# A change to a kernel

A Trainium2 kernel in raw Bass. Each change is traced through the code before it is run; then its result is given, and at the end why.

## The inputs

The reference program's inputs, by name, type and shape:

~~~text
x: float32 [16, 64, 256]
ctx_2048: float32 [16, 64, 256]
g_xattn: float32 [1]
g_ffn: float32 [1]
L0_xattn_gamma: float32 []
L0_ffn_w_gate: float32 [1024, 256]
L0_ffn_w_up: float32 [1024, 256]
L0_ffn_w_down: float32 [256, 1024]
L0_ffn_ln_weight: float32 [1024]
~~~

## The kernel

This version passes the check below. Parts that the changes do not touch are left out, as marked.

~~~python
import concourse.bass as bass
from concourse import mybir
from contextlib import ExitStack
F32 = mybir.dt.float32
BF16 = mybir.dt.bfloat16
ALU = mybir.AluOpType
ACT = mybir.ActivationFunctionType
AX = mybir.AxisListType
P = 128
UNITS, ROWS, COLS = 16, 64, 256
TILES, DH = 8, 8
INNER = 1024
KC, IC = COLS // P, INNER // P
PER = UNITS
# ... lines 15 to 21 left out
KROWS = 9 * DH
PAIRS = TILES // 2 - 1
DMA = 16
STACKS = 3
VBUFS = 3
LAG = 18
# ... lines 28 to 52 stand in the diff
def unit_of(n):
    t, r, a, g = place(n)
    return 8 * r + 2 * g + a
def ring_order():
    order = []
    for n in range(STEPS):
        if n < TOTAL:
            order.append(("max", n))
        if n - TURN in ENDS:
# ... lines 62 to 69 stand in the diff
                order += [("low", t), ("high", t)] if item == "turn_h" and t >= LATE else [(item, t)]
        for h in range(2):
            t = due(f"gu{h}", n)
            if t is not None:
                order += [("gate", (t, h)), ("up", (t, h))]
    return order
RING = ring_order()
# ... lines 77 to 79 left out
def build(nc, xh_d, kh_d, vt_d, gx_d, gf_d, gamma_d, wg_d, wu_d, wd_d, lnw_d, scr_q, scr_k, scr_o, scr_i, out_d):
    ctx = ExitStack()
    with ctx:
        def sb(name, shape, dt):
            return ctx.enter_context(nc.sbuf_tensor(name, shape, dt))
        def ps(name, shape, dt):
            return ctx.enter_context(nc.psum_tensor(name, shape, dt))
        def sem(name):
            return ctx.enter_context(nc.semaphore(name))
        xh = sb("xh", [P, TILES, COLS], F32)
        kh = sb("kh", [P, TILES, COLS], F32)
        qf = sb("qf", [P, TILES, COLS], F32)
        rq = sb("rq", [P, 2, COLS], F32)
        rk = sb("rk", [P, 2, COLS], F32)
        qp = sb("qp", [P, TILES, 3, COLS], BF16)
        kp = sb("kp", [P, TILES, 3, COLS], BF16)
        qs = sb("qs", [P, STACKS, SPAN], BF16)
        ks = sb("ks", [P, STACKS, SPAN], BF16)
# ... lines 98 to 106 stand in the diff
        inv = sb("inv", [P, 2, COLS // DH], F32)
        invt = sb("invt", [P, 2, COLS], F32)
        stats = sb("stats", [P, TILES, 6], F32)
        mv = sb("mv", [P, TILES, 2], F32)
        ve = sb("ve", [P, TILES], F32)
        rs = sb("rs", [P, TILES], F32)
        mhalf = sb("mhalf", [P, TILES], F32)
# ... lines 114 to 120 stand in the diff
        wf = sb("wf", [P, 3, 2 * INNER], F32)
        wt = sb("wt", [P, 3, 2 * INNER], BF16)
        wgt = wt[:, 0, :].rearrange("p (c n) -> p c n", c=KC)
        wut = wt[:, 1, :].rearrange("p (c n) -> p c n", c=KC)
# ... lines 125 to 154 left out
        w_in = [sem(f"w_in{n}") for n in range(3)]
        pool_step = sem("pool_step"); dve_step = sem("dve_step")
        k_ones = sem("k_ones"); q_zero = sem("q_zero"); consts = sem("consts")
        q_stat = sem("q_stat"); q_mean = sem("q_mean"); q_rstd = sem("q_rstd"); q_normed = sem("q_normed")
        q1_cast = sem("q1_cast"); q1_left = sem("q1_left"); q2_cast = sem("q2_cast"); q3_done = sem("q3_done")
        k1_cast = sem("k1_cast"); k1_left = sem("k1_left"); k2_cast = sem("k2_cast"); k3_done = sem("k3_done")
        q_out = [sem(f"q_out{n}") for n in range(TILES)]
        k_out = [sem(f"k_out{n}") for n in range(TILES)]
# ... lines 163 to 177 stand in the diff
        a_stat = sem("a_stat"); a_mean = sem("a_mean"); a_normed = sem("a_normed"); a_max = sem("a_max")
        a_scaled = sem("a_scaled"); a_round = sem("a_round"); x_int = sem("x_int")
        a_var = sem("a_var"); a_rstd = sem("a_rstd"); a_clip = sem("a_clip"); a_scale = sem("a_scale")
        x_turned = sem("x_turned"); x_copied = sem("x_copied")
        gu_done = sem("gu_done"); tanh_done = sem("tanh_done"); z_half = sem("z_half"); z_done = sem("z_done")
        squared = sem("squared"); y_done = sem("y_done"); y_max = sem("y_max")
        y_scaled = sem("y_scaled"); y_int = sem("y_int")
# ... lines 185 to 190 left out
        def bank(kind, at):
            return sr[SLOT[kind, at] % BANKS]
        def halves_of(kind, at):
            return bank(kind, at)[:, :].bitcast(BF16).rearrange("p (c n) -> p c n", n=P)
        def shifts_in(h):
            return DMA * sum(1 if hi - lo == 8 else 2 for lo, hi in GROUPS[h % 2:h + 1:2])
        def group_rows(h):
            lo, hi = GROUPS[h]
            return 2 * (hi - lo)
        @block.sync
        def _(sp):
# ... lines 202 to 234 left out
            def parts_to_dram(pair):
                sp.wait_ge(k2_cast, 3 + pair)
                sp.wait_ge(k3_done, 3 + pair)
                for t in (2 + 2 * pair, 3 + 2 * pair):
                    k_to_dram(t)
                sp.wait_ge(q2_cast, 3 + pair)
                sp.wait_ge(q3_done, 3 + pair)
                for t in (2 + 2 * pair, 3 + 2 * pair):
                    q_to_dram(t)
            def shift_rows(h):
# ... lines 245 to 251 stand in the diff
                else:
# ... lines 253 to 263 stand in the diff
                src = scr_o[t]
                sp.dma_start(den[:, t % 2, :], bass.AP(src.tensor, src.offset + DH * COLS, [
                    [COLS // DH, DH], [2 * DH * COLS, UNITS], [1, COLS // DH]])).then_inc(den_in[t % 2], DMA)
                sp.dma_start(num[:, t % 2, :], bass.AP(src.tensor, src.offset, [
                    [COLS, DH], [2 * DH * COLS, UNITS], [1, COLS]])).then_inc(num_in[t % 2], DMA)
            def inv_to_dram(t):
                sp.wait_ge(inverted, t + 1)
# ... lines 271 to 281 left out
            def load_pair(pair):
                load_xk(2 + 2 * pair, 4 + 2 * pair, 2 + pair)
# ... lines 284 to 302 left out
            sp.wait_ge(q2_cast, 2)
            sp.wait_ge(q3_done, 2)
            q_to_dram(1)
            load_keys(0, HALF, SPAN, stack_in[0])
# ... lines 307 to 336 stand in the diff
                    store(t)
            for par in range(2):
                sp.wait_ge(o_out[par], DMA * TILES // 2)
        @block.gpsimd
        def _(pool):
            steps = [0]
            def step(ins):
                steps[0] += 1
                ins.then_inc(pool_step, 1)
                pool.wait_ge(pool_step, steps[0])
# ... lines 347 to 353 left out
            def split_pair(pair):
                two = slice(2 + 2 * pair, 4 + 2 * pair)
                q = qf[:, two, :].rearrange("p t n -> p (t n)")
                k = kh[:, two, :].rearrange("p t n -> p (t n)")
                rstd_q(two.start, two.stop)
                step(nc.gpsimd.tensor_scalar(nm[:, two], mv[:, two, 0], -1.0, None, ALU.mult))
                pool.wait_ge(q_rstd, two.stop)
                for t in range(two.start, two.stop):
                    nc.gpsimd.tensor_scalar(qf[:, t, :], xh[:, t, :], nm[:, t:t + 1], rs[:, t:t + 1],
                                            ALU.add, ALU.mult).then_inc(q_normed, 1)
                pool.wait_ge(k1_cast, 3 + pair)
                nc.gpsimd.tensor_tensor(k, k, high_half(k), ALU.subtract).then_inc(k1_left, 1)
                pool.wait_ge(q1_cast, 3 + pair)
                pool.wait_ge(q_normed, two.stop)
                nc.gpsimd.tensor_tensor(q, q, high_half(q), ALU.subtract).then_inc(q1_left, 1)
                pool.wait_ge(k1_left, 3 + pair)
                nc.gpsimd.tensor_tensor(kp[:, two, 2, :], kh[:, two, :],
                                        high_half(k).rearrange("p (t n) -> p t n", n=COLS), ALU.subtract).then_inc(k3_done, 1)
                pool.wait_ge(q1_left, 3 + pair)
                nc.gpsimd.tensor_tensor(qp[:, two, 2, :], qf[:, two, :],
                                        high_half(q).rearrange("p (t n) -> p t n", n=COLS), ALU.subtract).then_inc(q3_done, 1)
            def clear_values(buf):
                step(nc.gpsimd.memset(vw[:, buf, :, :, :, :], 0.0))
                for a in range(2):
                    step(nc.gpsimd.memset(vw[:, buf, a, :, :, 16 * a + 8:16 * a + 16], 1.0))
            step(nc.gpsimd.memset(mhalf[:, :], -0.5))
            step(nc.gpsimd.memset(mone[:, :], -1.0))
            ones_rows(0)
            rstd_q(0, 1)
            pool.wait_ge(q_rstd, 1)
# ... lines 384 to 415 stand in the diff
                nc.gpsimd.tensor_tensor(num[:, t % 2, :], num[:, t % 2, :], invt[:, t % 2, :], ALU.mult).then_inc(att_done, 1)
                pool.wait_ge(att_done, t + 1)
                nc.gpsimd.tensor_tensor(xh[:, t, :], xh[:, t, :], num[:, t % 2, :], ALU.add).then_inc(finished, 1)
            def col(v, t):
# ... lines 420 to 434 left out
            def scale_x(t):
# ... lines 436 to 444 left out
            def weigh(t):
# ... lines 446 to 449 left out
            def scale_y(t):
# ... lines 451 to 459 left out
                nc.gpsimd.tensor_scalar(y[:, t % 2, :], y[:, t % 2, :], col(sh, t), ROUND, ALU.mult, ALU.add).then_inc(y_scaled, 1)
                nc.gpsimd.tensor_scalar(col(osc, t), col(ah, t), cd[:, 0:1], None, ALU.mult).then_inc(y_step, 1)
            def rstd_y(t):
                pool.wait_ge(y_var, t - LATE + 1)
                nc.gpsimd.tensor_tensor(col(rh, t), col(vh, t), mhalf[:, 0:1], ALU.pow).then_inc(y_rstd, 1)
            def cut_weight(n):
                pool.wait_ge(w_rounded, n + 1)
# ... lines 467 to 480 stand in the diff
                t = due("norm", n)
                if t is not None:
                    if t < LATE_NORM:
                        norm_x(t)
# ... lines 485 to 502 left out
        def _(act):
# ... lines 504 to 516 left out
            first = scr_q[0].rearrange("a d u c -> (a d) (u c)")
# ... lines 518 to 520 left out
            def key_pair(pair, part, done):
                two = slice(2 + 2 * pair, 4 + 2 * pair)
                k = kh[:, two, :].rearrange("p t n -> p (t n)")
                cast(kp[:, two, part, :], high_half(k).rearrange("p (t n) -> p t n", n=COLS), done)
            def query_pair(pair, part, done):
                two = slice(2 + 2 * pair, 4 + 2 * pair)
# ... lines 527 to 532 left out
            def load_weight(n):
                chunks = (KC, KC, IC)[n]
                act.dma_start(wf[:, n, :].rearrange("p (c n) -> p c n", c=chunks), w_v[n]).then_inc(w_in[n], DMA)
            def first_parts(pair):
                act.wait_ge(k_in[2 + pair], DMA)
                key_pair(pair, 0, k1_cast)
                act.wait_ge(q_normed, 4 + 2 * pair)
                query_pair(pair, 0, q1_cast)
            def second_parts(pair):
                act.wait_ge(k1_left, 3 + pair)
                key_pair(pair, 1, k2_cast)
                act.wait_ge(q1_left, 3 + pair)
                query_pair(pair, 1, q2_cast)
            def exp(m):
# ... lines 547 to 549 left out
                act.wait_ge(scored, m + 1)
                nc.scalar.activation(pr[:, b % PR_BUFS, m % 4, :], bank("score", m)[:, :], ACT.Exp,
                                     scale=float(DH) ** -0.5).then_inc(exp_done, 1)
            def cast_maxima(h):
# ... lines 554 to 565 stand in the diff
                nc.scalar.activation(wt[:, n, :], wf[:, n, :], ACT.Abs, accum_out=wsum[:, n:n + 1]).then_inc(w_abs, 1)
            def round_weight(n):
                act.wait_ge(w_stat, 2)
                nc.scalar.activation(wf[:, n, :], wf[:, n, :], ACT.Copy, scale=winv[:, n:n + 1], bias=ROUND).then_inc(w_rounded, 1)
            def int_x(t):
# ... lines 571 to 579 left out
            def tanh_gate(t, h):
                act.wait_ge(gu_done, 2 * t + h + 1)
                act.wait_ge(a_scaled, 2 * t + 1)
                if t >= 1:
                    act.wait_ge(z_done, 2 * (t - 1) + h + 1)
                if t == 0 and h == 0:
                    act.wait_ge(k3_done, 3)
                nc.scalar.activation(th[:, h, :], bank("gate", (t, h))[:, :], ACT.Tanh, scale=ghs[:, t:t + 1]).then_inc(tanh_done, 1)
# ... lines 588 to 596 left out
            def square(t):
# ... lines 598 to 601 left out
            def int_y(t):
# ... lines 603 to 611 left out
            def int_low(t):
# ... lines 613 to 616 left out
                else:
                    act.wait_ge(h_turned, LATE)
                nc.scalar.activation(yi[:, 0:512], y[:, t % 2, 0:512], ACT.Copy, bias=-ROUND).then_inc(yi_low, 1)
            def copy_low(t):
                act.wait_ge(low_turned, t - LATE + 1)
# ... lines 622 to 629 stand in the diff
                t = due("copy_h", n)
                if t is not None:
                    if t < LATE:
# ... lines 633 to 652 stand in the diff
                        copy_sums(t, r)
                t = due("int_x", n)
# ... lines 655 to 663 stand in the diff
                t = due("square", n)
                if t is not None:
                    square(t)
                t = due("int_y", n)
                if t is not None:
                    if t < LATE:
                        int_y(t)
# ... lines 671 to 673 left out
        def _(dve):
# ... lines 675 to 680 left out
            def split_q(t):
                dve.wait_ge(q_rstd, t + 1)
                nc.vector.tensor_scalar(qf[:, t, :], xh[:, t, :], mv[:, t, 0:1], rs[:, t:t + 1],
                                        ALU.subtract, ALU.mult).then_inc(q_normed, 1)
                dve.wait_ge(q_normed, t + 1)
                nc.vector.tensor_tensor(rq[:, t, :], qf[:, t, :], high_half(qf[:, t, :]), ALU.subtract).then_inc(q1_left, 1)
                dve.wait_ge(q1_left, t + 1)
                nc.vector.tensor_tensor(qp[:, t, 2, :], rq[:, t, :], high_half(rq[:, t, :]), ALU.subtract).then_inc(q3_done, 1)
            def split_k(t):
                nc.vector.tensor_tensor(rk[:, t, :], kh[:, t, :], high_half(kh[:, t, :]), ALU.subtract).then_inc(k1_left, 1)
# ... lines 691 to 696 stand in the diff
            split_k(0)
            dve.wait_ge(x_in[1], DMA)
            mean_q(1)
            split_q(0)
# ... lines 701 to 704 left out
            def mean_pair(pair):
                dve.wait_ge(x_in[2 + pair], DMA)
                for t in (2 + 2 * pair, 3 + 2 * pair):
                    mean_q(t)
            mean_pair(0)
            zero_rows(2)
            def gate_values():
                dve.wait_ge(tanhed, 1)
                nc.vector.tensor_scalar(cx[:, :], tg[:, 0:1], gates[:, 2:3], None, ALU.mult).then_inc(gated, 1)
            def reduce(n):
# ... lines 715 to 735 stand in the diff
                    dve.wait_ge(inv_out[t % 2], DMA * (t // 2))
                nc.vector.reciprocal(inv[:, t % 2, :], den[:, t % 2, :]).then_inc(inverted, 1)
            def weigh_means():
                dve.wait_ge(w_summed, 1)
                nc.vector.tensor_scalar(wmean[:, :], bank("weights", 0)[:, 0:3], 1.0 / (COLS * INNER), CLIP_EPS, ALU.mult, ALU.max).then_inc(w_stat, 1)
                dve.wait_ge(w_stat, 1)
                nc.vector.reciprocal(winv[:, :], wmean[:, :]).then_inc(w_stat, 1)
# ... lines 743 to 751 left out
            def max_x(t):
# ... lines 753 to 759 left out
            def late_scale_x(t):
                i = t - LATE_NORM
                dve.wait_ge(a_rstd, i + 1)
                nc.vector.tensor_scalar(xn[:, t % 2, :], xh[:, t, :], mv2[:, t, 0:1], rs2[:, t:t + 1],
                                        ALU.subtract, ALU.mult).then_inc(a_normed, 1)
                max_x(t)
                dve.wait_ge(a_max, t + 1)
                nc.vector.tensor_scalar(ams[:, t:t + 1], am[:, t:t + 1], CLIP_EPS, 1.0 / QMAX, ALU.max, ALU.mult).then_inc(a_clip, 1)
                dve.wait_ge(a_clip, i + 1)
                nc.vector.reciprocal(asc[:, t:t + 1], ams[:, t:t + 1]).then_inc(a_scale, 1)
                dve.wait_ge(a_scale, i + 1)
# ... lines 771 to 779 stand in the diff
                gate, up = bank("gate", (t, h)), bank("up", (t, h))
                half = slice(h * 512, (h + 1) * 512)
                dve.wait_ge(tanh_done, 2 * t + h + 1)
                nc.vector.scalar_tensor_tensor(out=th[:, h, :], in0=th[:, h, :], scalar=1.0, in1=gate[:, :],
                                               op0=ALU.add, op1=ALU.mult).then_inc(z_half, 1)
# ... lines 785 to 810 left out
            def step(ins):
                steps[0] += 1
                ins.then_inc(y_step, 1)
                dve.wait_ge(y_step, steps[0])
# ... lines 815 to 846 left out
            def max_y(t):
# ... lines 848 to 850 left out
            def result(t):
                dve.wait_ge(down_done, t + 1)
                if t >= 2:
                    dve.wait_ge(o_out[t % 2], DMA * (t // 2))
                dve.wait_ge(y_step, min(t + 1, LATE) if t < LATE else LATE + 7 * (t - LATE + 1))
                nc.vector.scalar_tensor_tensor(out=ot[:, t % 2, :], in0=bank("down", t)[:, 0:COLS], scalar=osc[:, t:t + 1], in1=xh[:, t, :],
                                               op0=ALU.mult, op1=ALU.add).then_inc(o_ready, 1)
# ... lines 858 to 873 stand in the diff
                    late_attention(t)
                t = due("mean", n)
                if t is not None:
                    mean_x(t)
                    if t >= LATE_NORM:
# ... lines 879 to 911 left out
        def _(pe):
            def ring_free(who):
                i = SLOT[who] - BANKS
                if i >= 0:
                    kind, at = RING[i]
                    if kind == "max":
                        pe.wait_ge(max_taken, at + 1)
                    elif kind == "gate":
                        pe.wait_ge(z_half, 2 * at[0] + at[1] + 1)
                    elif kind == "up":
                        pe.wait_ge(z_done, 2 * at[0] + at[1] + 1)
                    elif kind == "weights":
                        pe.wait_ge(w_stat, 1)
# ... lines 925 to 931 stand in the diff
                        pe.wait_ge(h_copied, at + 1)
                    elif kind == "low":
# ... lines 934 to 939 stand in the diff
                t, u = n // PER, unit_of(n)
                if n == 0:
                    pe.wait_ge(early_in, 4 * DMA)
                elif n == PER // 2 or (n % PER == 0):
                    pe.wait_ge(stack_in[t % STACKS], DMA * (4 + 5 * (t // STACKS)))
                ring_free(("max", n))
                for c in range(KC):
                    at = u * COLS + c * P
                    mm = nc.tensor.matmul(bank("max", n)[:, c * COLS:(c + 1) * COLS], qs[:, t % STACKS, at:at + P],
# ... lines 949 to 959 stand in the diff
                    pe.wait_ge(shift_in[h % 2], shifts_in(h))
                ring_free(("score", m))
                for c in range(KC):
                    at = u * COLS + c * P
                    mm = nc.tensor.matmul(bank("score", m)[:, c * COLS:(c + 1) * COLS], ks[:, t % STACKS, at:at + P],
                                          qs[:, t % STACKS, u * COLS:(u + 1) * COLS], start=True, stop=True)
                mm.then_inc(scored, 1)
            def values(b, c):
                t, r, a, _ = place(4 * b)
                pe.wait_ge(exp_done, 4 * b + 4)
                if b % 4 == 0 and c == 0:
                    pe.wait_ge(v_filled, 2 * t + 2)
                if a == 0 and c == 0:
                    pe.wait_ge(o_copied, 2 * t + r)
                for g in range(4):
                    mm = nc.tensor.matmul(ob[32 * g:32 * g + 32, r, :], vw[:, t % VBUFS, a, c, 4 * r + g, :],
                                          pr[:, b % PR_BUFS, g, c * COLS:(c + 1) * COLS],
                                          start=(a == 0 and c == 0), stop=(a == 1 and c == KC - 1))
                mm.then_inc(pv_done, 1)
            def sum_weights():
# ... lines 980 to 985 stand in the diff
                for c in range(KC):
                    mm = nc.tensor.transpose(halves_of("turn_x", t)[:, c, :], xi[:, c * P:(c + 1) * P], identb[:, :])
                mm.then_inc(x_turned, 1)
            def gate_up(t, h):
# ... lines 990 to 994 left out
                for kind, w in (("gate", wgt), ("up", wut)):
                    ring_free((kind, (t, h)))
                    for c in range(KC):
                        mm = nc.tensor.matmul(bank(kind, (t, h))[:, :], xt[:, c, :], w[:, c, h * 512:(h + 1) * 512],
                                              start=(c == 0), stop=(c == KC - 1))
                mm.then_inc(gu_done, 1)
            def turn_h(t):
                pe.wait_ge(y_int, t + 1)
                ring_free(("turn_h", t))
                for c in range(IC):
                    mm = nc.tensor.transpose(halves_of("turn_h", t)[:, c, :], yi[:, c * P:(c + 1) * P], identb[:, :])
                mm.then_inc(h_turned, 1)
            def turn_half(t, kind, ready, done):
                first = 0 if kind == "low" else IC // 2
                pe.wait_ge(ready, t - LATE + 1)
                ring_free((kind, t))
                for c in range(IC // 2):
                    at = (first + c) * P
                    mm = nc.tensor.transpose(halves_of(kind, t)[:, c, :], yi[:, at:at + P], identb[:, :])
                mm.then_inc(done, 1)
            def down(t):
# ... lines 1016 to 1018 left out
                for c in range(IC):
# ... lines 1020 to 1025 left out
                    mm = nc.tensor.matmul(bank("down", t)[:, 0:COLS], ht[:, c, :], wdt[:, c, :], start=(c == 0), stop=(c == IC - 1))
                mm.then_inc(down_done, 1)
            pe.wait_ge(consts, 1)
            for n in range(STEPS):
# ... lines 1030 to 1035 left out
                for c in range(KC):
                    b, rest = divmod(n - LAG - 6 - c, 4)
                    if rest == 0 and b % 2 == 0 and b < TOTAL // 4 and b >= 0:
                        values(b, c)
# ... lines 1040 to 1048 stand in the diff
                t = due("turn_x", n)
                if t is not None:
                    turn_x(t)
                t = due("turn_h", n)
                if t is not None:
                    if t < LATE:
# ... lines 1055 to 1086 left out
               nc.dram_tensor("scr_o", (TILES, 2, P, COLS), F32, kind="Internal").ap(),
# ... lines 1088 to 1092 left out
~~~

## The check

Each version is built for the chip and then run in the instruction-level simulator with its race detector on. The run must end, and the outputs must be finite and agree with the reference within bounds. A version can fail by a data race, a semaphore race, a deadlock, NaN or inf, wrong values, a read of memory that it has not written, or a refusal by the build. The simulator fills memory that was never written with NaN and refuses most reads of bytes that still belong to an earlier tile.

## Change 1, to the kernel above

~~~diff
--- before.py
+++ after.py
@@ -28,25 +28,70 @@
 PR_BUFS = 3
 LATE, LATE_NORM = 4, 5
 BANKS = 7
-TURN = 3
+TURNED = TILES - 1
+CAST = 3
+CUT = 3
+SHIFT = 4
+TURN = 2
+PAD = 16
+SMALL = PAD + 2 * 8 + PAD + 2 * 4
 EDGES = [0, 4] + list(range(8, TOTAL - 7, 8)) + [TOTAL - 4, TOTAL]
 GROUPS = list(zip(EDGES[:-1], EDGES[1:]))
 GROUP_OF = [next(h for h, (lo, hi) in enumerate(GROUPS) if lo <= n < hi) for n in range(TOTAL)]
 ENDS = {hi: h for h, (lo, hi) in enumerate(GROUPS)}
-SUMS_AT = {"copy0": 30, "copy1": 38, "sums": 39, "tokens": 42, "invert": 44, "inv_out": 45, "inv_in": 47, "attention": 50}
-NORM_AT = {"mean": 53, "var": 54, "norm": 55, "max_x": 57, "scale_x": 58, "int_x": 60, "turn_x": 61, "copy_x": 62}
-FF_AT = {"gu0": 64, "tanh0": 65, "z0": 66, "gu1": 68, "tanh1": 69, "z1": 70, "weigh": 71, "square": 72, "max_y": 75,
-         "scale_y": 76, "int_y": 80, "turn_h": 85, "copy_h": 86, "down": 91, "result": 92}
-LATE_NORM_AT = {"mean": 53, "norm": 55, "int_x": 57, "turn_x": 59, "copy_x": 60}
-LATE_FF_AT = {"gu0": 64, "tanh0": 65, "z0": 66, "gu1": 66, "tanh1": 67, "sq0": 67, "z1": 68, "sq1": 69, "rms": 71,
-              "scale_y": 74, "int_y": 76, "turn_h": 82, "copy_h": 83, "down": 85, "result": 87}
-STEPS = PER * TILES + 90
+AT = {
+    "copy0": [30, 46, 62, 78, 94, 110, 126, 142],
+    "copy1": [38, 54, 70, 86, 102, 118, 134, 150],
+    "sums0": [31, 47, 63, 79, 95, 111, 127, None],
+    "sums1": [39, 55, 71, 87, 103, 119, 135, None],
+    "tokens": [41, 57, 73, 89, 105, 121, 137, None],
+    "invert": [44, 60, 76, 92, 108, 124, 140, None],
+    "inv_out": [45, 61, 77, 93, 109, 125, 141, None],
+    "inv_in": [47, 63, 79, 95, 111, 127, 143, None],
+    "turn_sums": [None, None, None, None, None, None, None, 151],
+    "attention": [50, 66, 82, 98, 114, 130, 146, 153],
+    "mean": [53, 69, 85, 101, 117, 133, 149, 165],
+    "var": [54, 70, 86, 102, 118, None, None, None],
+    "norm": [55, 71, 87, 103, 119, 135, 151, 167],
+    "max_x": [57, 73, 89, 105, 121, None, None, None],
+    "scale_x": [58, 74, 90, 106, 122, None, None, None],
+    "int_x": [60, 76, 92, 108, 124, 137, 153, 169],
+    "turn_x": [61, 77, 93, 109, 125, 139, 155, 171],
+    "copy_x": [62, 78, 94, 110, 126, 140, 156, 172],
+    "gu0": [64, 80, 96, 112, 128, 144, 160, 176],
+    "tanh0": [65, 81, 97, 113, 129, 145, 161, 177],
+    "z0": [66, 82, 98, 114, 130, 146, 162, 178],
+    "gu1": [68, 84, 100, 116, 130, 146, 162, 178],
+    "tanh1": [69, 85, 101, 117, 131, 147, 163, 179],
+    "z1": [70, 86, 102, 118, 132, 148, 164, 180],
+    "weigh": [71, 87, 103, 119, None, None, None, None],
+    "square": [72, 88, 104, 120, None, None, None, None],
+    "sq0": [None, None, None, None, 131, 147, 163, 179],
+    "sq1": [None, None, None, None, 133, 149, 165, 181],
+    "max_y": [75, 91, 107, 123, None, None, None, None],
+    "rms": [None, None, None, None, 135, 151, 167, 183],
+    "scale_y": [76, 92, 108, 124, 138, 154, 170, 186],
+    "int_y": [80, 96, 112, 128, 140, 156, 172, 188],
+    "turn_h": [85, 101, 117, 133, 146, 162, 178, 194],
+    "copy_h": [86, 102, 118, 134, 147, 163, 179, 195],
+    "down": [91, 107, 123, 139, 149, 165, 181, 197],
+    "result": [92, 108, 124, 140, 151, 167, 183, 199],
+}
+STEPS = max(n for slots in AT.values() for n in slots if n is not None) + 2
+PAIR_AT = [0, 16, 24]
+LOAD_AT = [0, 0, 10]
+VALUES_AT = 14
+WEIGHT_AT = (20, 26, 32)
+ABS_AT = (40, 45, 50)
+ROUND_AT = (53, 55, 57)
+CUT_AT = (55, 57, 72)
+NORM_W_AT = 38
+SUM_W_AT = 51
+STACK_AT = 3
+FILL_AT = (0, 8, 20)
+CONST_AT = 30
 def due(item, n):
-    for t in range(TILES):
-        for table in (SUMS_AT, LATE_NORM_AT if t >= LATE_NORM else NORM_AT, LATE_FF_AT if t >= LATE else FF_AT):
-            if item in table and n == PER * t + table[item]:
-                return t
-    return None
+    return AT[item].index(n) if n in AT[item] else None
 def place(n):
     t, k = divmod(n, PER)
     return t, k // 8, (k // 4) % 2, k % 4
@@ -62,8 +107,10 @@
             order.append(("turn", ENDS[n - TURN]))
         if 0 <= n - LAG < TOTAL:
             order.append(("score", n - LAG))
-        if n == 51:
+        if n == SUM_W_AT:
             order.append(("weights", 0))
+        if due("turn_sums", n) == TURNED:
+            order.append(("sums", TURNED))
         for item in ("down", "turn_x", "turn_h"):
             t = due(item, n)
             if t is not None:
@@ -98,9 +145,11 @@
         vt = sb("vt", [P, KC, TILES, UNITS, DH], F32)
         vw = sb("vw", [P, VBUFS, 2, KC, 8, 32], F32)
         pr = sb("pr", [P, PR_BUFS, 4, 2 * COLS], F32)
-        mx = sb("mx", [P, 2, 2 * 8], F32)
-        mxp = sb("mxp", [P, 2, 2, 2 * 8], BF16)
+        mx = sb("mx", [P, 2, SMALL + 2 * 4 + 2 * 4], F32)
+        mh = sb("mh", [2 * 2 * 8, 2, P], BF16)
         mp = sb("mp", [2 * 2 * 8, 2, P], BF16)
+        second = sb("second", [2 * 2 * 8, 2], F32)
+        ident = sb("ident", [P, P], F32)
         osb = sb("osb", [P, 2, 2, COLS], F32)
         num = sb("num", [P, 2, COLS], F32)
         den = sb("den", [P, 2, COLS // DH], F32)
@@ -114,7 +163,8 @@
         nm = sb("nm", [P, TILES], F32)
         mone = sb("mone", [P, 1], F32)
         identb = sb("identb", [P, P], BF16)
-        ones = sb("ones", [P, P], F32)
+        ones = qf[:, 2, 0:P]
+        turns = qf[:, 0:2, :].rearrange("p w (r m) -> p w r m", r=2)
         gates = sb("gates", [P, 3], F32)
         tg = sb("tg", [P, 2], F32)
         cx = sb("cx", [P, 1], F32)
@@ -163,15 +213,15 @@
         early_in = sem("early_in")
         stack_in = [sem(f"stack_in{n}") for n in range(STACKS)]
         shift_in = [sem(f"shift_in{n}") for n in range(2)]
-        max_scored = sem("max_scored"); max_taken = sem("max_taken")
-        max_high = sem("max_high"); max_split = sem("max_split"); max_turned = sem("max_turned"); max_cast = sem("max_cast")
+        max_padded = sem("max_padded"); max_scored = sem("max_scored"); max_taken = sem("max_taken")
+        max_cut = sem("max_cut"); max_turned = sem("max_turned"); max_cast = sem("max_cast")
         scored = sem("scored"); exp_done = sem("exp_done"); v_filled = sem("v_filled")
         pv_done = sem("pv_done"); o_copied = sem("o_copied")
         sums_out = [sem(f"sums_out{n}") for n in range(2)]
         num_in = [sem(f"num_in{n}") for n in range(2)]; den_in = [sem(f"den_in{n}") for n in range(2)]
         inverted = sem("inverted")
         inv_out = [sem(f"inv_out{n}") for n in range(2)]; inv_in = [sem(f"inv_in{n}") for n in range(2)]
-        att_done = sem("att_done"); finished = sem("finished")
+        sums_turned = sem("sums_turned"); turns_set = sem("turns_set"); att_done = sem("att_done"); finished = sem("finished")
         tanhed = sem("tanhed"); gated = sem("gated")
         w_abs = sem("w_abs"); w_summed = sem("w_summed"); w_stat = sem("w_stat")
         w_rounded = sem("w_rounded"); w_cut = sem("w_cut"); w_ready = sem("w_ready")
@@ -245,7 +295,7 @@
                 lo, hi = GROUPS[h]
                 t, r, a, _ = place(lo)
                 rows = 2 * group_rows(h)
-                sp.wait_ge(max_cast, h + 1)
+                sp.wait_ge(max_cut, h + 1)
                 row = qs[KROWS:KROWS + 2, t % STACKS, r * HALF:(r + 1) * HALF]
                 if hi - lo == 8:
                     sp.dma_start(row.rearrange("o (h q) -> o h q", q=P), mp[0:rows, h % 2, :]).then_inc(shift_in[h % 2], DMA)
@@ -253,11 +303,11 @@
                     row = row.rearrange("o (g k q) -> o g k q", g=4, q=P)
                     for c in range(KC):
                         sp.dma_start(row[:, :, 2 * a + c, :], mp[c:rows:2, h % 2, :]).then_inc(shift_in[h % 2], DMA)
-            def sums_to_dram(t):
-                sp.wait_ge(o_copied, 2 * t + 2)
-                sp.dma_start(scr_o[t].rearrange("r p n -> p r n"), osb[:, t % 2, :, :]).then_inc(sums_out[t % 2], DMA)
+            def sums_to_dram(t, r):
+                sp.wait_ge(o_copied, 2 * t + r + 1)
+                sp.dma_start(scr_o[t, r], osb[:, t % 2, r, :]).then_inc(sums_out[t % 2], DMA)
             def sums_by_token(t):
-                sp.wait_ge(sums_out[t % 2], DMA * (t // 2 + 1))
+                sp.wait_ge(sums_out[t % 2], 2 * DMA * (t // 2 + 1))
                 if t >= 2:
                     sp.wait_ge(inverted, t - 1)
                     sp.wait_ge(finished, t - 1)
@@ -307,30 +357,31 @@
             for n, g in enumerate((gx_d, gf_d, gamma_d)):
                 sp.dma_start(gates[:, n:n + 1], g.rearrange("(a n) -> a n", a=1).to_broadcast((P, 1))).then_inc(gate_in, DMA)
             next_stack(1)
-            load_pair(1)
             load_values(0, 0, 2)
             for n in range(STEPS):
-                if n - TURN - 2 in ENDS:
-                    shift_rows(ENDS[n - TURN - 2])
-                if n == 10:
-                    load_pair(2)
-                if n in (12, 20, 28):
-                    parts_to_dram((n - 12) // 8)
-                if n == 14:
+                if n - SHIFT in ENDS:
+                    shift_rows(ENDS[n - SHIFT])
+                for pair in range(PAIRS):
+                    if pair >= 1 and n == LOAD_AT[pair]:
+                        load_pair(pair)
+                    if n == PAIR_AT[pair] + 12:
+                        parts_to_dram(pair)
+                if n == VALUES_AT:
                     load_values(1, 2, TILES)
-                if n % PER == 3 and 2 <= n // PER + 1 < TILES:
+                if n % PER == STACK_AT and 2 <= n // PER + 1 < TILES:
                     next_stack(n // PER + 1)
-                t = due("sums", n)
-                if t is not None:
-                    sums_to_dram(t)
+                for r in range(2):
+                    t = due(f"sums{r}", n)
+                    if t is not None and t < TURNED:
+                        sums_to_dram(t, r)
                 t = due("tokens", n)
-                if t is not None:
+                if t is not None and t < TURNED:
                     sums_by_token(t)
                 t = due("inv_out", n)
-                if t is not None:
+                if t is not None and t < TURNED:
                     inv_to_dram(t)
                 t = due("inv_in", n)
-                if t is not None:
+                if t is not None and t < TURNED:
                     inv_by_token(t)
                 t = due("result", n - 1)
                 if t is not None:
@@ -384,32 +435,41 @@
             rstd_q(1, 2)
             pool.wait_ge(q_rstd, 2)
             ones_rows(1)
-            step(nc.gpsimd.memset(identb[:, :], 0.0))
-            nc.gpsimd.affine_select(out=identb[:, :], in_=identb[:, :], compare_op=ALU.not_equal, fill=1.0,
+            step(nc.gpsimd.memset(ident[:, :], 0.0))
+            nc.gpsimd.affine_select(out=ident[:, :], in_=ident[:, :], compare_op=ALU.not_equal, fill=1.0,
                                     base=0, pattern=[[-1, P]], channel_multiplier=1).then_inc(consts, 1)
             pool.wait_ge(consts, 1)
+            nc.gpsimd.tensor_copy(identb[:, :], ident[:, :]).then_inc(consts, 1)
+            step(nc.gpsimd.memset(second[:, :], 0.0))
+            for n, rows in enumerate((2 * 8, 8)):
+                nc.gpsimd.affine_select(out=second[:, n:n + 1], in_=second[:, n:n + 1], compare_op=ALU.is_gt, fill=-1.0,
+                                        base=rows, pattern=[[0, 1]], channel_multiplier=-1).then_inc(consts, 1)
+            pool.wait_ge(consts, 4)
             ones_rows(2)
             split_pair(0)
-            pool.wait_ge(q3_done, 3)
-            clear_values(0)
             def fill_values(t):
                 for a in range(2):
                     src = vt[:, :, t, :, :].rearrange("p c (g two) d -> p c g two d", two=2)[:, :, :, a, :]
                     nc.gpsimd.tensor_scalar(vw[:, t % VBUFS, a, :, :, 16 * a:16 * a + 8], src, cx[:, :], None,
                                             ALU.mult).then_inc(v_filled, 1)
-            pool.wait_ge(vt_in[0], DMA)
-            pool.wait_ge(gated, 1)
-            fill_values(0)
-            split_pair(1)
-            pool.wait_ge(q3_done, 4)
-            clear_values(1)
-            fill_values(1)
-            split_pair(2)
-            pool.wait_ge(q3_done, 5)
-            clear_values(2)
-            pool.wait_ge(vt_in[1], DMA)
-            fill_values(2)
-            nc.gpsimd.memset(ones[:, :], 1.0).then_inc(consts, 1)
+            def first_values(t):
+                clear_values(t)
+                if t == 0:
+                    pool.wait_ge(vt_in[0], DMA)
+                    pool.wait_ge(gated, 1)
+                elif t == 2:
+                    pool.wait_ge(vt_in[1], DMA)
+                fill_values(t)
+            def late_constants():
+                pool.wait_ge(q3_done, 3)
+                pool.wait_ge(q2_cast, 3)
+                nc.gpsimd.memset(ones[:, :], 1.0).then_inc(consts, 1)
+                step(nc.gpsimd.memset(turns[:, :, :, :], 0.0))
+                from_pv = ident[:, :].rearrange("k (u w d) -> k w d u", w=2, d=DH)
+                for w in range(2):
+                    for r in range(2):
+                        to_token = turns[:, w, r, :].rearrange("k (d r u) -> k d r u", d=DH, r=2)[:, :, r, :]
+                        nc.gpsimd.tensor_copy(to_token, from_pv[:, w]).then_inc(turns_set, 1)
             def add_attention(t):
                 pool.wait_ge(inv_in[t % 2], DMA * (t // 2 + 1))
                 pool.wait_ge(num_in[t % 2], DMA * (t // 2 + 1))
@@ -467,14 +527,21 @@
                 nc.gpsimd.tensor_scalar(wf[:, n, :], wf[:, n, :], ROUND + 1.0, ROUND - 1.0, ALU.min, ALU.max).then_inc(w_cut, 1)
                 pool.wait_ge(w_cut, n + 1)
                 nc.gpsimd.tensor_scalar(wt[:, n, :], wf[:, n, :], -ROUND, 1.0, ALU.add, ALU.mult).then_inc(w_ready, 1)
-            for n in range(3 * PER, STEPS):
+            for n in range(STEPS):
                 T, p = divmod(n, PER)
-                if p == 0 and T < TILES:
+                if n in FILL_AT:
+                    first_values(FILL_AT.index(n))
+                for pair in range(1, PAIRS):
+                    if n == PAIR_AT[pair]:
+                        split_pair(pair)
+                if n == CONST_AT:
+                    late_constants()
+                if p == 0 and VBUFS <= T < TILES:
                     pool.wait_ge(pv_done, 8 * (T - VBUFS + 1))
                     fill_values(T)
-                if n in (55, 57, 72):
+                if n in CUT_AT:
                     pool.wait_ge(w_stat, 5)
-                    cut_weight((55, 57, 72).index(n))
+                    cut_weight(CUT_AT.index(n))
                 t = due("attention", n)
                 if t is not None and t < LATE_NORM:
                     add_attention(t)
@@ -554,12 +621,12 @@
                 rows = 2 * group_rows(h)
                 act.wait_ge(max_turned, h + 1)
                 if h >= 2:
-                    act.wait_ge(shift_in[h % 2], shifts_in(h - 2))
-                nc.scalar.activation(mp[0:rows, h % 2, :], halves_of("turn", h)[0:rows, 0, :], ACT.Copy).then_inc(max_cast, 1)
+                    act.wait_ge(max_cut, h - 1)
+                nc.scalar.activation(mh[0:rows, h % 2, :], bank("turn", h)[0:rows, 0:P], ACT.Copy).then_inc(max_cast, 1)
             def copy_sums(t, r):
                 act.wait_ge(pv_done, 8 * t + 4 * r + 4)
                 if t >= 2:
-                    act.wait_ge(sums_out[t % 2], DMA * (t // 2))
+                    act.wait_ge(sums_out[t % 2], 2 * DMA * (t // 2))
                 nc.scalar.activation(osb[:, t % 2, r, :], ob[:, r, :], ACT.Copy).then_inc(o_copied, 1)
             def sum_weight(n):
                 act.wait_ge(w_in[n], DMA)
@@ -622,8 +689,8 @@
                 act.wait_ge(down_done, t)
                 nc.scalar.activation(ht[:, 0:IC // 2, :], halves_of("low", t)[:, 0:IC // 2, :], ACT.Copy).then_inc(low_copied, 1)
             for n in range(STEPS):
-                if n - TURN - 1 in ENDS:
-                    cast_maxima(ENDS[n - TURN - 1])
+                if n - CAST in ENDS:
+                    cast_maxima(ENDS[n - CAST])
                 t = due("copy_x", n)
                 if t is not None:
                     copy_xt(t)
@@ -633,20 +700,25 @@
                         copy_ht(t)
                     else:
                         copy_low(t)
+                for h in range(2):
+                    t = due(f"tanh{h}", n)
+                    if t is not None:
+                        tanh_gate(t, h)
                 if 0 <= n - LAG < TOTAL:
                     exp(n - LAG)
-                if n in (4, 11, 19):
-                    first_parts((4, 11, 19).index(n))
-                if n in (8, 16, 24):
-                    second_parts(n // 8 - 1)
-                if n in (20, 26, 32):
-                    load_weight((n - 20) // 6)
-                if n == 38:
+                for pair in range(PAIRS):
+                    if n == PAIR_AT[pair] + 4:
+                        first_parts(pair)
+                    if n == PAIR_AT[pair] + 8:
+                        second_parts(pair)
+                if n in WEIGHT_AT:
+                    load_weight(WEIGHT_AT.index(n))
+                if n == NORM_W_AT:
                     act.dma_start(lnw[:, :], lnw_d.rearrange("(a n) -> a n", a=1).to_broadcast((P, INNER))).then_inc(lnw_in, DMA)
-                if n in (40, 45, 50):
-                    sum_weight((n - 40) // 5)
-                if n in (53, 55, 57):
-                    round_weight((n - 53) // 2)
+                if n in ABS_AT:
+                    sum_weight(ABS_AT.index(n))
+                if n in ROUND_AT:
+                    round_weight(ROUND_AT.index(n))
                 for r in range(2):
                     t = due(f"copy{r}", n)
                     if t is not None:
@@ -655,9 +727,6 @@
                 if t is not None:
                     int_x(t)
                 for h in range(2):
-                    t = due(f"tanh{h}", n)
-                    if t is not None:
-                        tanh_gate(t, h)
                     t = due(f"sq{h}", n)
                     if t is not None:
                         square_half(t, h)
@@ -691,6 +760,7 @@
                 dve.wait_ge(k1_left, t + 1)
                 nc.vector.tensor_tensor(kp[:, t, 2, :], rk[:, t, :], high_half(rk[:, t, :]), ALU.subtract).then_inc(k3_done, 1)
             zero_rows(0)
+            nc.vector.memset(mx[:, :, :], 0.0).then_inc(max_padded, 1)
             dve.wait_ge(x_in[0], DMA)
             mean_q(0)
             dve.wait_ge(k_in[0], DMA)
@@ -715,21 +785,22 @@
                 h = GROUP_OF[n]
                 lo, hi = GROUPS[h]
                 t, r, a, g = place(n)
-                at = 2 * g + a if hi - lo == 8 else g
+                at, first = (2 * g + a, PAD) if hi - lo == 8 else (g, SMALL)
+                if n == 0:
+                    dve.wait_ge(max_padded, 1)
                 if n == lo and h >= 2:
-                    dve.wait_ge(max_split, h - 1)
+                    dve.wait_ge(max_turned, h - 1)
                 dve.wait_ge(max_scored, n + 1)
-                nc.vector.tensor_reduce(mx[:, h % 2, 2 * at:2 * at + 2], bank("max", n)[:, :].rearrange("p (c n) -> p c n", c=KC),
+                nc.vector.tensor_reduce(mx[:, h % 2, first + 2 * at:first + 2 * at + 2], bank("max", n)[:, :].rearrange("p (c n) -> p c n", c=KC),
                                         axis=AX.X, op=ALU.max, negate=True).then_inc(max_taken, 1)
-            def split_maxima(h):
-                rows = group_rows(h)
-                dve.wait_ge(max_taken, GROUPS[h][1])
+            def cut_maxima(h):
+                rows = 2 * group_rows(h)
+                dve.wait_ge(max_cast, h + 1)
                 if h >= 2:
-                    dve.wait_ge(max_turned, h - 1)
-                parts = mxp[:, h % 2, :, :].rearrange("p n r -> p (n r)")
-                nc.vector.tensor_copy(parts[:, 0:rows], mx[:, h % 2, 0:rows]).then_inc(max_high, 1)
-                dve.wait_ge(max_high, h + 1)
-                nc.vector.tensor_tensor(parts[:, rows:2 * rows], mx[:, h % 2, 0:rows], parts[:, 0:rows], ALU.subtract).then_inc(max_split, 1)
+                    dve.wait_ge(shift_in[h % 2], shifts_in(h - 2))
+                lower = second[0:rows, 0 if rows == 4 * 8 else 1:1 if rows == 4 * 8 else 2]
+                nc.vector.scalar_tensor_tensor(out=mp[0:rows, h % 2, :], in0=mh[0:rows, h % 2, :], scalar=lower,
+                                               in1=bank("turn", h)[0:rows, 0:P], op0=ALU.mult, op1=ALU.add).then_inc(max_cut, 1)
             def invert(t):
                 dve.wait_ge(den_in[t % 2], DMA * (t // 2 + 1))
                 if t >= 2:
@@ -771,9 +842,16 @@
                 nc.vector.tensor_scalar(xn[:, t % 2, :], xn[:, t % 2, :], asc[:, t:t + 1], ROUND, ALU.mult, ALU.add).then_inc(a_round, 1)
             def late_attention(t):
                 dve.wait_ge(finished, t)
-                dve.wait_ge(inv_in[t % 2], DMA * (t // 2 + 1))
-                dve.wait_ge(num_in[t % 2], DMA * (t // 2 + 1))
-                nc.vector.tensor_tensor(num[:, t % 2, :], num[:, t % 2, :], invt[:, t % 2, :], ALU.mult).then_inc(att_done, 1)
+                if t < TURNED:
+                    dve.wait_ge(inv_in[t % 2], DMA * (t // 2 + 1))
+                    dve.wait_ge(num_in[t % 2], DMA * (t // 2 + 1))
+                    nc.vector.tensor_tensor(num[:, t % 2, :], num[:, t % 2, :], invt[:, t % 2, :], ALU.mult).then_inc(att_done, 1)
+                else:
+                    sums = bank("sums", t)[:, :].rearrange("p (w n) -> p w n", w=2)
+                    dve.wait_ge(sums_turned, 1)
+                    nc.vector.reciprocal(invt[:, t % 2, :], sums[:, 1, :]).then_inc(inverted, 1)
+                    dve.wait_ge(inverted, t + 1)
+                    nc.vector.tensor_tensor(num[:, t % 2, :], sums[:, 0, :], invt[:, t % 2, :], ALU.mult).then_inc(att_done, 1)
                 dve.wait_ge(att_done, t + 1)
                 nc.vector.tensor_tensor(xh[:, t, :], xh[:, t, :], num[:, t % 2, :], ALU.add).then_inc(finished, 1)
             def gate_up(t, h):
@@ -858,16 +936,16 @@
             for n in range(STEPS):
                 if n < TOTAL:
                     reduce(n)
-                if n in ENDS:
-                    split_maxima(ENDS[n])
-                if n in (6, 14):
-                    mean_pair((n - 6) // 8 + 1)
+                if n - CUT in ENDS:
+                    cut_maxima(ENDS[n - CUT])
+                if n in PAIR_AT[1:]:
+                    mean_pair(PAIR_AT.index(n))
                 if n == 2:
                     gate_values()
-                if n == 52:
+                if n == SUM_W_AT + 1:
                     weigh_means()
                 t = due("invert", n)
-                if t is not None:
+                if t is not None and t < TURNED:
                     invert(t)
                 t = due("attention", n)
                 if t is not None and t >= LATE_NORM:
@@ -925,7 +1003,7 @@
                     elif kind == "score":
                         pe.wait_ge(exp_done, at + 1)
                     elif kind == "turn":
-                        pe.wait_ge(max_cast, at + 1)
+                        pe.wait_ge(max_cut, at + 1)
                     elif kind == "turn_x":
                         pe.wait_ge(x_copied, at + 1)
                     elif kind == "turn_h":
@@ -934,6 +1012,8 @@
                         pe.wait_ge(low_copied, at - LATE + 1)
                     elif kind == "high":
                         pe.wait_ge(high_copied, at - LATE + 1)
+                    elif kind == "sums":
+                        pe.wait_ge(att_done, TILES)
                     else:
                         pe.wait_ge(o_ready, at + 1)
             def score_for_max(n):
@@ -949,11 +1029,13 @@
                                           ks[:, t % STACKS, u * COLS:(u + 1) * COLS], start=True, stop=True)
                 mm.then_inc(max_scored, 1)
             def turn_maxima(h):
-                rows = 2 * group_rows(h)
-                pe.wait_ge(max_split, h + 1)
+                rows = group_rows(h)
+                pe.wait_ge(max_taken, GROUPS[h][1])
                 ring_free(("turn", h))
-                parts = mxp[:, h % 2, :, :].rearrange("p n r -> p (n r)")
-                nc.tensor.transpose(halves_of("turn", h)[0:rows, 0, :], parts[:, 0:rows], identb[:, :]).then_inc(max_turned, 1)
+                first = PAD if rows == 2 * 8 else SMALL
+                out = bank("turn", h)[0:2 * rows, 0:P]
+                nc.tensor.matmul(out, mx[:, h % 2, first:first + 2 * rows], ident[:, :], start=True, stop=False)
+                nc.tensor.matmul(out, mx[:, h % 2, first - rows:first + rows], ident[:, :], start=False, stop=True).then_inc(max_turned, 1)
             def score(m):
                 t, u, h = m // PER, unit_of(m), GROUP_OF[m]
                 if m == GROUPS[h][0]:
@@ -980,6 +1062,15 @@
                 pe.wait_ge(w_abs, 3)
                 ring_free(("weights", 0))
                 nc.tensor.matmul(bank("weights", 0)[:, 0:3], ones[:, :], wsum[:, :], start=True, stop=True).then_inc(w_summed, 1)
+            def turn_sums(t):
+                ring_free(("sums", t))
+                pe.wait_ge(turns_set, 4)
+                pe.wait_ge(o_copied, 2 * t + 2)
+                for w in range(2):
+                    for r in range(2):
+                        mm = nc.tensor.matmul(bank("sums", t)[:, w * COLS:(w + 1) * COLS], turns[:, w, r, :], osb[:, t % 2, r, :],
+                                              start=(r == 0), stop=(r == 1))
+                mm.then_inc(sums_turned, 1)
             def turn_x(t):
                 pe.wait_ge(x_int, t + 1)
                 ring_free(("turn_x", t))
@@ -1040,9 +1131,11 @@
                     b, rest = divmod(n - LAG - 5 - c, 4)
                     if rest == 0 and b % 2 == 1 and b < TOTAL // 4 and b >= 0:
                         values(b, c)
-                if n == 51:
-                    pe.wait_ge(consts, 2)
+                if n == SUM_W_AT:
+                    pe.wait_ge(consts, 5)
                     sum_weights()
+                if due("turn_sums", n) == TURNED:
+                    turn_sums(TURNED)
                 t = due("down", n)
                 if t is not None:
                     down(t)
~~~

### Trace

1. Hunks in order.
 - Tables: `AT` replaces the offset tables; `TURN` goes 3→2; `CAST`, `CUT`, `SHIFT` are new.
 - Ring: `("sums", 7)` is added.
 - SBUF: `mx` is widened and padded, `mxp` removed, `mh`, `second` and F32 `ident` added; `ones` and `turns` become views of `qf`.
 - Semaphores: `max_padded`, `max_cut`, `sums_turned`, `turns_set`.
 - SP: `shift_rows` waits `max_cut`; sums leave in two DMAs per tile; tile 7 skips DRAM.
 - Pool: constants, `first_values`, `late_constants`, one loop from n=0.
 - ACT: `cast_maxima` writes `mh`; tanh moves ahead of exp.
 - DVE: memset of `mx`, `cut_maxima`, PSUM path for tile 7.
 - PE: `turn_maxima` as two matmuls, `turn_sums`, consts 5.

2. Table values. Old t=5 `int_x` was 80+57=137, new 137; old t=4 `gu1` was 64+66=130, new 130; old t=4 `turn_h` was 64+82=146, new 146. Sampled entries match. Tile 7 attention moves from 162 to 153. `result` ends at 199, `STEPS`=201, and the last store is at n=200, inside the loop.

3. Pad layout. `PAD`=16, big block 16:32, zeros 32:48, `SMALL`=56, so zeros 48:56, small block 56:64, zeros 64:72; width 72. Big group (rows 16): first matmul takes 16:48 (values, zeros), second takes 0:32 (zeros, values). Small group (rows 8): 56:72, then 48:64. The summed output is values in the lower rows and again in the upper rows. `start=True, stop=False` then `start=False, stop=True` covers identical rows and columns, so the second adds correctly under the Trainium skill's PSUM accumulation rule. Do any zeros get overwritten? Reduce writes 16+2*at with at≤7 or 56+2*at with at≤3; none.

4. `mx` ordering. The memset increments `max_padded`; `reduce(0)` waits 1. PE reads after `max_taken`, which follows. Reuse of slot h%2: `dve.wait_ge(max_turned, h - 1)` counts group h-2 as turned. Closed.

5. Split arithmetic. `second` column 0 is 0 where 16-p>0 and -1 elsewhere; column 1 uses 8. rows=32 picks column 0, rows=16 column 1. Lower rows: mh*0+max written as bf16, the high part. Upper rows: max-mh, the low part. That is the old row order of `mp`. Operands: one PSUM tensor, SBUF starting at partition 0, bf16 output in SBUF; legal.

6. Is `second` written before DVE reads it? DVE waits only `max_cast`, and PE's opening `consts` wait is 1, while `second` comes at consts 3 and 4. First cut is at n=7. Its `max_cast` comes from ACT at n=7, after `first_parts(0)` at n=4, which holds `act.wait_ge(q_normed, 4)`. DVE supplies only two of those; Pool supplies the others in `split_pair(0)`, after `pool.wait_ge(consts, 4)`. The read is therefore ordered.

7. Reuse of `mh`, `mp` and the turn bank. ACT waits `max_cut` h-1 before `mh`; DVE waits `shift_in[h % 2]` at `shifts_in(h - 2)` before `mp`; PE's ring waits `max_cut` at+1, which implies the ACT read is over because DVE waited `max_cast`. ACT and DVE never read the bank together.

8. Could the later bank release deadlock? The cut at E+3 follows `reduce(E+3)`, so a max at E+3 landing seven ring places after the turn would cycle. While max runs, n≤127, step E+2 has n%8 of 2, or 6 for the short groups at E=4 and 124 (n=6, 126). No down, turn_x, turn_h or gate entry falls on such a step before 130; between turn and max(E+3) there is at most one score. At n=130: turn, score 112, gate, up; then scores 113, 114, 115 and turn_h(3) at 133 is seven later, needing the cut of 131. Closed. Later: down(4) at 149 needs gate(5,0), z at 146; sums at 151 needs up(5,0), also 146; up(6,1) at 162 needs `att_done` 8 from 153. No cycle.

9. Startup order. Pool before the loop runs `split_pair(0)`, needing ACT n=4. Pool n=0 waits `gated`, DVE n=2. Pool 16 needs `mean_pair(1)`, DVE 16; ACT 20 needs Pool 16; ACT 24 feeds SP 28. Pair 2: 24, 28, 32, 36. SP 19 loads tile 2, written to DRAM at SP 12; SP 51 loads tile 4, SP 28; SP 83 loads tile 6, SP 36. Exp(14) at ACT 32 needs group 2's shift at SP 20. Scores start at lo+18 and a shift at lo+12 for a full group. No cycle is visible.

10. Values. `first_values` at 0, 8, 20; `vt_in[1]` load is SP 14. Tile 0 values start at n=24; PE waits `v_filled`. Fill for T≥3 keeps its `pv_done` wait.

11. `ones` and `turns` over `qf` tiles 0 to 2. Readers: DVE's leftover subtractions, ACT's high casts, Pool's pair 0 work. `late_constants` waits `q3_done` 3 and `q2_cast` 3. Five `q3_done` increments may be out by then, so can Pool's own three satisfy 3 without DVE's? Earlier, Pool's `q1_left` wait of 3 in `split_pair(0)` needs both DVE subtractions, the last DVE reads of `qf` 0 and 1; the third `q2_cast` follows ACT's earlier casts on a strict FIFO queue. The old data is finished with. Whether lines 125 to 154 place another view on `qf` is left out and stays open.

12. Constant counts. ident 1, identb 2, second 3 and 4, ones 5. PE reads `ident` after 1, and identb and ones after `pe.wait_ge(consts, 5)` at n=51, before turn_x at 61. `turns_set` is waited at 4 after a step-waited memset.

13. Tile 7 permutation. PV partition is 16*(2g+a)+8w+d, matching `ident` columns (u w d). Output m = 16d+8r+u, the same partition order as the DMA's [DH, UNITS] walk. With w=1 every d row is the ones row, so sums[:,1,:] is the full denominator per token. r=0 and r=1 accumulate; w=1's start clears bits, not w=0's finished data.

14. Tile 7 ordering. PE waits `o_copied` 16 (copy at 150; last values at 148). DVE waits `sums_turned` 1, `inverted` 8 (seven earlier plus this one), `att_done` 8. Slots num[1], invt[1] were last used by t=5, covered by `finished` ≥7. Each DVE instruction reads at most one PSUM tensor.

15. Sums DMA counts. Two per tile: reader waits 32*(t//2+1), ACT waits 32*(t//2). For t=7 that is 96, exactly tiles 1, 3, 5. Closed.

16. ACT tanh before exp. tanh at n needs gate_up at n-1; PE there needs only work of earlier steps. Closed. SBUF changes by +448-128+512+8+512-512=840 bytes before padding; no total can be formed.

17. Forecast. No fault follows from the printed lines. The riskiest new access is DVE's read of `second`, closed by `act.wait_ge(q_normed, 4 + 2 * pair)` ahead of the first cast. The remaining doubt is the unseen aliases on `qf` and the unseen SBUF total. The version is expected to pass.

Verdict before the run: it passes the check (chance of passing: 75 in 100).

### Result

The version passed the check.

## Why change 1 passed

A near version was refused by the build:

~~~text
AssertionError: matmul: the stationary operand (lhsT) lowers to [[32, 128], [0, 2], [1, 8]], which must be a [K, M] pattern with exactly one free dimension (got 3 dims including the partition dim); slice or rearrange lhsT so its free dims merge (the compiler back end: "RHS AP can only have one free dimension")
  line 1169, in kernel: build(nc, *args, *scratch, out)
  line 976, in build: @block.tensor
  line 1110, in _: turn_maxima(ENDS[n - TURN])
  line 1024, in turn_maxima: nc.tensor.transpose(bank("turn", h)[0:2 * rows, 0:P], twice, ident[:, :]).then_inc(max_turned, 1)
~~~

From that version to this one (the hunks that bear on the fault; 3 others are left out):

~~~diff
--- before.py
+++ after.py
@@ -30,6 +30,10 @@
 BANKS = 7
 TURNED = TILES - 1
-CAST, CUT, SHIFT = 3, 3, 4
+CAST = 3
+CUT = 3
+SHIFT = 4
 TURN = 2
+PAD = 16
+SMALL = PAD + 2 * 8 + PAD + 2 * 4
 EDGES = [0, 4] + list(range(8, TOTAL - 7, 8)) + [TOTAL - 4, TOTAL]
 GROUPS = list(zip(EDGES[:-1], EDGES[1:]))
@@ -137,5 +146,5 @@
         vw = sb("vw", [P, VBUFS, 2, KC, 8, 32], F32)
         pr = sb("pr", [P, PR_BUFS, 4, 2 * COLS], F32)
-        mx = sb("mx", [P, 2, 2 * 8], F32)
+        mx = sb("mx", [P, 2, SMALL + 2 * 4 + 2 * 4], F32)
         mh = sb("mh", [2 * 2 * 8, 2, P], BF16)
         mp = sb("mp", [2 * 2 * 8, 2, P], BF16)
@@ -205,5 +214,5 @@
         stack_in = [sem(f"stack_in{n}") for n in range(STACKS)]
         shift_in = [sem(f"shift_in{n}") for n in range(2)]
-        max_scored = sem("max_scored"); max_taken = sem("max_taken")
+        max_padded = sem("max_padded"); max_scored = sem("max_scored"); max_taken = sem("max_taken")
         max_cut = sem("max_cut"); max_turned = sem("max_turned"); max_cast = sem("max_cast")
         scored = sem("scored"); exp_done = sem("exp_done"); v_filled = sem("v_filled")
@@ -751,4 +761,5 @@
                 nc.vector.tensor_tensor(kp[:, t, 2, :], rk[:, t, :], high_half(rk[:, t, :]), ALU.subtract).then_inc(k3_done, 1)
             zero_rows(0)
+            nc.vector.memset(mx[:, :, :], 0.0).then_inc(max_padded, 1)
             dve.wait_ge(x_in[0], DMA)
             mean_q(0)
@@ -775,9 +786,11 @@
                 lo, hi = GROUPS[h]
                 t, r, a, g = place(n)
-                at = 2 * g + a if hi - lo == 8 else g
+                at, first = (2 * g + a, PAD) if hi - lo == 8 else (g, SMALL)
+                if n == 0:
+                    dve.wait_ge(max_padded, 1)
                 if n == lo and h >= 2:
                     dve.wait_ge(max_turned, h - 1)
                 dve.wait_ge(max_scored, n + 1)
-                nc.vector.tensor_reduce(mx[:, h % 2, 2 * at:2 * at + 2], bank("max", n)[:, :].rearrange("p (c n) -> p c n", c=KC),
+                nc.vector.tensor_reduce(mx[:, h % 2, first + 2 * at:first + 2 * at + 2], bank("max", n)[:, :].rearrange("p (c n) -> p c n", c=KC),
                                         axis=AX.X, op=ALU.max, negate=True).then_inc(max_taken, 1)
             def cut_maxima(h):
@@ -1020,7 +1033,8 @@
                 pe.wait_ge(max_taken, GROUPS[h][1])
                 ring_free(("turn", h))
-                two = mx[:, h % 2, 0:rows]
-                twice = bass.AP(two.tensor, two.offset, [list(two.ap[0]), [0, 2], [1, rows]])
-                nc.tensor.transpose(bank("turn", h)[0:2 * rows, 0:P], twice, ident[:, :]).then_inc(max_turned, 1)
+                first = PAD if rows == 2 * 8 else SMALL
+                out = bank("turn", h)[0:2 * rows, 0:P]
+                nc.tensor.matmul(out, mx[:, h % 2, first:first + 2 * rows], ident[:, :], start=True, stop=False)
+                nc.tensor.matmul(out, mx[:, h % 2, first - rows:first + rows], ident[:, :], start=False, stop=True).then_inc(max_turned, 1)
             def score(m):
                 t, u, h = m // PER, unit_of(m), GROUP_OF[m]
@@ -1052,7 +1066,7 @@
                 ring_free(("sums", t))
                 pe.wait_ge(turns_set, 4)
-                for r in range(2):
-                    pe.wait_ge(o_copied, 2 * t + r + 1)
-                    for w in range(2):
+                pe.wait_ge(o_copied, 2 * t + 2)
+                for w in range(2):
+                    for r in range(2):
                         mm = nc.tensor.matmul(bank("sums", t)[:, w * COLS:(w + 1) * COLS], turns[:, w, r, :], osb[:, t % 2, r, :],
                                               start=(r == 0), stop=(r == 1))
~~~

The easiest place to break was `turn_maxima`, which must put each group's maxima into two sets of PSUM rows so that `cut_maxima` can take a high and a low part. The near version did this in one transpose with a repeated operand, `[list(two.ap[0]), [0, 2], [1, rows]]`. The message prints that operand as `[[32, 128], [0, 2], [1, 8]]` and states the deciding rule: lhsT must have exactly one free dimension. A step of 0 cannot merge with the step of 1.

The passing version gives plain slices, `mx[:, h % 2, first:first + 2 * rows]` and `mx[:, h % 2, first - rows:first + rows]`. Each has one free dimension of step 1. The zeros around the values make the two matmuls write values into lower and upper rows, and `start=False, stop=True` adds the second onto the first. The zeros come from `nc.vector.memset(mx[:, :, :], 0.0)`, ordered before the first reduce by `dve.wait_ge(max_padded, 1)`.

`turn_sums` also changed: the near version had r outside w, so the w=1 start fell inside the open w=0 group in one bank. By the Trainium skill's PSUM page that start clears the bits, and the r=1 product would replace the r=0 sum (not run). The passing order closes w=0 first.

On a chip. No chip run of this version is shown, and a pass in the simulator leaves that open.

The trace in hindsight. The forecast was right. Step 3 decided it, recounting the slices as 16:48 with 0:32 and 56:72 with 48:64 in a width of 72. It argued sums and zeros, and did not state the one-free-dimension rule for lhsT that the message gives. Step 13 closed the other real risk, the order of the two groups in the sums bank. Step 16's 840 bytes recounts. The pass settles the open SBUF total of step 16 and, for the simulator, the doubt in step 11 over other views on `qf`, which rested on left-out lines. Step 9's "No cycle is visible" also rested partly on left-out lines; the run ended.

To carry over. When a change makes a matmul repeat columns of its stationary operand, check that the lhsT pattern has one free dimension. If zero-padded slices replace the repeat, check that every pad column is zeroed before the first read and that both matmuls cover the same output.
